# A change to a kernel

A Trainium2 kernel in raw Bass. Each change is traced through the code before it is run; then its result is given, and at the end why.

## The inputs

The reference program's inputs, by name, type and shape:

~~~text
x: float32 [64, 32, 512]
itok_B_0_15: int32 [64]
itok_B_6_15: int32 [64]
itok_Bx16_0_63: int32 [64, 16]
itok_B_207_1644: int32 [64]
L0_cond_weights: float32 [16, 32, 32]
L1_cond_base_weight: float32 [512, 512]
L1_cond_base_bias: float32 [512]
L1_cond_lora_A_w: float32 [32, 16, 512]
L1_cond_lora_B_w: float32 [32, 512, 16]
L2_cond_Wq: float32 [4096, 512]
L2_cond_Wk: float32 [1024, 512]
L2_cond_Wv: float32 [1024, 512]
L2_cond_Wo: float32 [512, 4096]
L2_cond_q_norm_w: float32 [128]
L2_cond_k_norm_w: float32 [128]
L2_cond_k_cache: float32 [64, 32, 8, 128]
L2_cond_v_cache: float32 [64, 32, 8, 128]
L3_cond_weights: float32 [16, 32, 32]
~~~

## The kernel

This version passes the check below. Parts that the changes do not touch are left out, as marked.

~~~python
from contextlib import ExitStack
import concourse.bass as bass
import numpy as np
from concourse import mybir
F32 = mybir.dt.float32
F32R = mybir.dt.float32r
I32 = mybir.dt.int32
ALU = mybir.AluOpType
ACT = mybir.ActivationFunctionType
B, C, T = 64, 32, 512
D, HQ, HK = 128, 32, 8
REP = HQ // HK
PAGES, PSIZE, NPP = 64, 32, 16
L = NPP * PSIZE
RANK, LORAS = 16, 32
CONDS = 16
P = 128
BT = P // C
# ... lines 19 to 24 stand in the diff
NU = B * HK
SPLIT_AT = 5
SPLIT_LAG = 4
FIRST_AT = {8: 0, 13: 1}
LAG = 3
# ... lines 30 to 36 stand in the diff
NEG = -1e30
TWO_PI = 2.0 * np.pi
C1 = 6.28125
C2 = float(np.float32(1.93500518798828125e-3))
C3 = float(np.float32(TWO_PI - 6.28125 - 1.93500518798828125e-3))
ROUND = 1.5 * 2.0 ** 23
PI_IN = float(np.nextafter(np.float32(np.pi), np.float32(0)))
def ge(eng, sem, val):
    if not isinstance(val, int) or val > 0:
        eng.wait_ge(sem, val)
def build(nc, x, cond_row, id_row, bt_row, idx_pages, seq_tok, seq_all, w0, w3, wb, bias,
# ... lines 48 to 50 left out
    with ctx:
        def sb(name, shape, dt=F32):
            return ctx.enter_context(nc.sbuf_tensor(name, shape, dt))
# ... lines 54 to 57 left out
        qkT_d = nc.dram_tensor("qkT_d", (B, D, QKB, P), F32, kind="Internal").ap()
# ... lines 59 to 62 left out
        regA = sb("regA", [P, HQ * T])
        x2T_hi, x2T_lo = (rounded(f"x2T_{part}", atA, i * HC * NT * P, HC * NT * P)[:, :].rearrange("p (c n) -> p c n", c=HC)
                          for i, part in enumerate(("hi", "lo")))
        WSZ = H2 * T
        wo_hi, wo_lo = (rounded(f"wo_{part}", atA, i * WSZ, WSZ)[:, :] for i, part in enumerate(("hi", "lo")))
        wo_raw = regA[:, WSZ:2 * WSZ]
        KSZ, VSZ, OSZ = (NPP + 1) * HK * PSIZE, 4 * HK * D, VB * D
        KV = KSZ + VSZ + OSZ
        atK = -(-nc.sbuf_base // 32) * 32
        regK = sb("regK", [P, 2 * KV])
        k_sb = [regK[:, i * KV:i * KV + KSZ].rearrange("p (s h t) -> p s h t", s=NPP + 1, h=HK) for i in range(2)]
# ... lines 74 to 78 left out
        o3_parts = [rounded(f"o3_{part}", atK, KV + (2 + i) * H2 * P, H2 * P)[:, :] for i, part in enumerate(("hi", "lo"))]
        tabs = regK[:, KV:KV + 4 * NT * D].rearrange("p (k t d) -> p k t d", k=4, t=NT)
        at = [0]
        def inK(n):
            at[0] += n
            assert at[0] <= 2 * KV
            return regK[:, at[0] - n:at[0]]
        x2_sb = [inK(T) for _ in range(4)]
        wb_lo = rounded("wb_lo", atK, at[0], HC * T)[:, :]
        wb_sb = inK(HC * T)
        x_sb = [inK(T) for _ in range(4)]
        x1_sb = [inK(T) for _ in range(4)]
        x1T_sb = [inK(T) for _ in range(4)]
        bd0 = [inK(P) for _ in range(4)]
        a4 = [inK(BT * HC * RANK).rearrange("p (c n) -> p c n", c=HC) for _ in range(4)]
        b4 = [inK(T) for _ in range(4)]
# ... lines 95 to 101 stand in the diff
        def inC(n):
            at[0] += n
            assert at[0] <= CSZ
            return regC[:, at[0] - n:at[0]]
        def parts(name, n):
            at[0] += n
            assert at[0] <= CSZ
            return rounded(name, atC, at[0] - n, n)[:, :]
        w_hi = [parts(f"w_hi{i}", HC * T) for i in range(2)]
        w_raw = [regC[:, at[0] + i * HC * T:at[0] + (i + 1) * HC * T] for i in range(2)]
        w_lo = [parts(f"w_lo{i}", HC * T) for i in range(2)]
        t12 = [inC(T) for _ in range(4)]
        t1_sb = [t12[i].rearrange("p (h d) -> p h d", h=4) for i in range(2)]
        t2_sb = [t12[2 + i].rearrange("p (h d) -> p h d", h=4) for i in range(2)]
        trig = [regC[:, 4 * HC * T + i * NT * (D // 2):4 * HC * T + (i + 1) * NT * (D // 2)] for i in range(2)]
        wb_hi = rounded("wb_hi", atC, 4 * HC * T, HC * T)[:, :]
        qr_sb = [inC(T) for _ in range(4)]
        x1T_hi, x1T_lo = ([rounded(f"x1T_{part}{i}", atC, at[0] - 2 * T + (2 * k + i) * T, T)[:, :] for i in range(2)]
                          for k, part in enumerate(("hi", "lo")))
        st_sb = [inC(T) for _ in range(2)]
        sq_sb = inC(T)
        qn_sb = qr_sb[0].rearrange("p (k d) -> p k d", k=4)[:, 0:2, :]
        hmask = qr_sb[0][0:BT * RANK, 2 * P:3 * P]
        invf, seqi = qr_sb[0][:, 3 * P:3 * P + D // 2], qr_sb[0][:, 3 * P + D // 2:4 * P].bitcast(I32)
        idxi = qr_sb[1][:, 0:B * 4].bitcast(I32)
# ... lines 127 to 148 stand in the diff
        rowc = sb("rowc", [P, 1])
        seqt = sb("seqt", [P, NT], I32)
        pos = sb("pos", [P, NT])
        seqf = sb("seqf", [P, B])
        HD = D // 2
        ang, turns, red = (regK[:, KV + (i + 4) * NT * HD:KV + (i + 5) * NT * HD] for i in range(3))
# ... lines 155 to 161 stand in the diff
        ss = sb("ss", [P, 4, 4])
        sd = sb("sd", [P, 4, 4])
        rstd = sb("rstd", [P, 4, 4])
        epsc = sb("epsc", [P, 1])
        nmx = sb("nmx", [P, 4])
        rs = sb("rs", [P, 4])
        rinv = sb("rinv", [P, 4])
        warm = sb("warm", [P, 2])
        hold = sb("hold", [P, 4])
        S = [ctx.enter_context(nc.psum_tensor(f"S{i}", [P, 1024], F32)) for i in range(2)]
        bank4 = [ctx.enter_context(nc.psum_tensor(f"bank{i}", [P, 512], F32)) for i in range(4, 8)]
        bank = [S[0][:, 0:512], S[0][:, 512:1024], S[1][:, 0:512], S[1][:, 512:1024]] + [b[:, :] for b in bank4]
        pT, oP, yP = bank[4:6], bank[6], bank[7]
        S0 = 512 - 9 * PSIZE
        scores = [S[i][:, S0:S0 + KW] for i in range(2)]
# ... lines 177 to 183 left out
        s_ones, s_zero, s_zero3 = sem("s_ones"), sem("s_zero"), sem("s_zero3")
# ... lines 185 to 194 left out
        s_khi, s_klo = sem("s_khi"), sem("s_klo")
# ... lines 196 to 198 left out
        s_rot, s_qr, s_tq, s_qT = sem("s_rot"), sem("s_qr"), sem("s_tq"), sem("s_qT")
# ... lines 200 to 202 left out
        s_k = [sem(f"s_k{i}") for i in range(2)]
        s_v = [sem(f"s_v{i}") for i in range(2)]
        s_vs = [sem(f"s_vs{i}") for i in range(2)]
        s_qhi, s_qp = sem("s_qhi"), sem("s_qp")
        s_mask, s_qk, s_mx, s_exp, s_ri, s_p = (sem(f"s_{x}") for x in ("mask", "qk", "mx", "exp", "ri", "p"))
        s_ta, s_tb, s_evA, s_evB = sem("s_ta"), sem("s_tb"), sem("s_evA"), sem("s_evB")
        s_pv, s_po = sem("s_pv"), sem("s_po")
        s_ohi, s_oev, s_ost, s_ostst = sem("s_ohi"), sem("s_oev"), sem("s_ost"), sem("s_ostst")
        s_wo, s_x2r, s_x2y, s_x2yst = sem("s_wo"), sem("s_x2r"), sem("s_x2y"), sem("s_x2yst")
        s_o3 = [sem(f"s_o3{i}") for i in range(2)]
        s_xy = [sem(f"s_xy{i}") for i in range(2)]
        s_o3hi, s_o3lo, s_wo3, s_x3 = sem("s_o3hi"), sem("s_o3lo"), sem("s_wo3"), sem("s_x3")
        s_bd3 = [sem(f"s_bd3{i}") for i in range(2)]
        s_l3, s_out, s_outst = sem("s_l3"), sem("s_out"), sem("s_outst")
        LATE = 16 * 10
        KLOAD = 16 * (NPP + 2)
# ... lines 219 to 231 stand in the diff
                i, j, t = tile(i, j)
                sp.dma_start(x_sb[j], x[bass.ds(t, 1)].rearrange("a p n -> p (a n)")).then_inc(s_xin[j], 16)
            def load_b(i, j):
                i, j, t = tile(i, j)
                _, rows = nc.values_load_multi_w_load_instructions(
                    ids[0:1, bass.ds(t * BT, BT)], engines=SP, min_val=0, max_val=LORAS - 1)
                for b in range(BT):
                    sp.dma_start(b4[j][b * RANK:(b + 1) * RANK, :],
                                 lora_b[bass.ds(rows[b], 1)].rearrange("a r n -> r (a n)")).then_inc(s_bin[j], 16)
            for j in range(2):
                load_x(0, j)
# ... lines 243 to 266 left out
            for dst, src in ((seqt[:], seq_tok), (invf, invf_c), (rowc[:], row_c), (qn_sb[:, 0, :], qn), (qn_sb[:, 1, :], kn),
                             (btab[:], bt_row), (iota[:], iota_c), (seqi, seq_all), (idxi, idx_pages), (w3_sb[:], w3)):
                sp.dma_start(dst, src).then_inc(s_late, 16)
            sp.wait_ge(s_late, LATE)
            for j in range(VB):
                for t in range(NT):
                    sp.wait_ge(s_vc, j * NT + t + 1)
                    sp.dma_start(v_d[:, t * P:(t + 1) * P, j, :].rearrange("r p d -> p r d"),
                                 st_sb[t % 2].rearrange("p (r d) -> p r d", r=REP)).then_inc(s_vst[t % 2], 16)
                sp.wait_ge(s_vp, (j + 1) * NT)
                sp.wait_ge(s_w, 16 * (2 + j))
                sp.dma_start(w_raw[j], wqk[j].rearrange("p c n -> p (c n)")).then_inc(s_w, 16)
            def load_pages(b, par, first=0, count=NPP):
                _, pages = nc.values_load_multi_w_load_instructions(
                    btab[0:1, bass.ds(b * NPP + first, count)], engines=SP, min_val=0, max_val=PAGES - 1)
                for n in range(count):
                    sp.dma_start(k_sb[par][:, first + n, :, :].rearrange("p h t -> p (h t)"),
                                 kT_cache[bass.ds(pages[n], 1)].rearrange("a p n -> p (a n)")).then_inc(s_k[par], 16)
            def load_own(b, par):
                sp.dma_start(k_sb[par][:, NPP, :, :].rearrange("p h t -> p (h t)"),
                             qkT_d[bass.ds(b, 1), :, HK:QKB, :].rearrange("a p e n -> p (a e n)")).then_inc(s_k[par], 16)
                sp.dma_start(q_sb[par][:, :],
                             qkT_d[bass.ds(b, 1), :, 0:HK, :].rearrange("a p e n -> p (a e n)")).then_inc(s_k[par], 16)
            def load_own_v(b, par):
                for r in range(REP):
                    sp.dma_start(vo_sb[par][r * C:(r + 1) * C, :],
                                 v_d[r, bass.ds(b * C, C), :, :].rearrange("p j d -> p (j d)")).then_inc(s_vs[par], 16)
            sp.wait_ge(s_x2T, NT)
            for j in range(4):
                sp.wait_ge(s_x2st[j], 16 * (NT // 4))
            load_pages(0, 0)
            def store_qk(e, t):
                sp.wait_ge(s_qT, e * NT + t + 1)
                sp.dma_start(qkT_d[t * BT:(t + 1) * BT, :, bass.ds(e, 1), :].rearrange("b p a n -> p b (a n)"),
# ... lines 301 to 304 left out
                    for t in range(NT):
                        store_qk(e, t)
                        if t == NT - LAG:
                            sp.dma_start(w_raw[k],
                                         wqk[bass.ds(e + 2, 1)].rearrange("a p c n -> p (a c n)")).then_inc(s_w, 16)
            for t in range(NT):
                store_qk(QKB - 2, t)
            for t in range(NT):
                store_qk(QKB - 1, t)
                if t == 2:
                    for j in range(2):
                        sp.wait_ge(s_vst[j], 16 * VB * NT // 2)
                    sp.wait_ge(s_qst[0], 16 * ((QKB - 1) * NT // 2 + 1))
                    load_own(0, 0)
                    load_own_v(0, 0)
                if 4 <= t < 12:
                    load_pages(1, 1, (t - 4) * 2, 2)
            load_own(1, 1)
            load_own_v(1, 1)
            for j in range(2):
                sp.wait_ge(s_qst[j], 16 * QKB * NT // 2)
            sp.dma_start(wo_raw, wo[0]).then_inc(s_wo_in, 16)
            def group(g, first, last):
# ... lines 328 to 334 stand in the diff
                        sp.wait_ge(s_po, g * (2 * BT) + 2 * (k + 1))
                        load_own_v(b, k % 2)
                    sp.wait_ge(s_ost, g * BT + (k + 1))
# ... lines 338 to 344 stand in the diff
                        sp.wait_ge(s_x2y, g)
                        sp.dma_start(x2_d[bass.ds(g - 1, 1)].rearrange("a p n -> p (a n)"), x2r).then_inc(s_x2yst, 16)
                    if k == 1:
                        ge(sp, s_x2yst, g * 16)
                        sp.dma_start(x2r, x2_d[bass.ds(g, 1)].rearrange("a p n -> p (a n)")).then_inc(s_x2r, 16)
            group(0, True, False)
            with sp.Fori(1, NT - 1) as g:
# ... lines 352 to 358 stand in the diff
                sp.dma_start(o3_raw[i], oT_d[bass.ds(g, 1)].rearrange("a p b n -> p (a b n)")).then_inc(s_o3[i], 16)
            def load_xy(g, i):
                sp.dma_start(xy[i], x2_d[bass.ds(g, 1)].rearrange("a p n -> p (a n)")).then_inc(s_xy[i], 16)
            def store_out(g, i):
                sp.wait_ge(s_out, g + 1)
                sp.dma_start(out[bass.ds(g, 1)].rearrange("a p n -> p (a n)"), xy[i]).then_inc(s_outst, 16)
            for i in range(2):
                load_o(i, i)
            sp.wait_ge(s_x2y, NT)
            sp.dma_start(x2_d[NT - 1], x2r).then_inc(s_x2yst, 16)
# ... lines 369 to 371 left out
            sp.wait_ge(s_ostst, 16 * B)
# ... lines 373 to 390 left out
        def _(pool):
# ... lines 392 to 394 left out
            def pick(i, j):
                ge(pool, s_hmm, i * 4 - 3 + j)
                _, rows = nc.values_load_multi_w_load_instructions(
                    ids[0:1, bass.ds(i * 16 + 4 * j, BT)], engines=PL, min_val=0, max_val=LORAS - 1)
# ... lines 399 to 403 left out
                pick(0, j)
            with pool.Fori(1, NT // 4) as i:
                for j in range(4):
                    pick(i, j)
            pool.wait_ge(s_x2T, NT)
            for j in range(4):
                pool.wait_ge(s_x2st[j], 16 * (NT // 4))
            def next_idx(b, k):
                nc.gpsimd.tensor_copy(idx[k][:], idx_all[:, bass.ds(b * 4, 4)]).then_inc(s_idx, 1)
            def gather_v(k, par, m):
# ... lines 414 to 421 stand in the diff
            next_idx(2, 2)
            pool.wait_ge(s_idx, 2)
            for m in range(4):
                gather_v(0, 0, m)
            def add_halves(e, t):
                pool.wait_ge(s_rot, e * NT + t + 1)
                ge(pool, s_tq, e * NT + t - 3)
                qv = qr_sb[t % 4].rearrange("p (h d) -> p h d", h=4)
                for lo, hi in ((0, HD), (HD, 0)):
                    nc.gpsimd.tensor_tensor(qv[:, :, lo:lo + HD], t1_sb[t % 2][:, :, lo:lo + HD],
                                            t2_sb[t % 2][:, :, hi:hi + HD], ALU.add).then_inc(s_qr, 1)
            for t in range(NT):
                add_halves(0, t)
# ... lines 435 to 456 stand in the diff
                        b = g * BT + (k + 2)
                        pool.wait_ge(s_idx, b + 1)
                        pool.wait_ge(s_po, g * (2 * BT) + 2 * (k + 1))
                        next_idx(b + 1, (k + 3) % 4)
# ... lines 461 to 471 stand in the diff
                step(0, u)
                if 2 <= u < 6:
                    gather_v(1, 1, u - 2)
            with pool.Fori(0, NT - 1) as g:
                for u in range(ROT, UG):
                    step(g, u)
                for u in range(ROT):
                    step(g + 1, u)
            for u in range(ROT, UG):
                step(NT - 1, u)
            pool.wait_ge(s_po, NU // 4)
# ... lines 483 to 485 left out
        def _(act):
            def pick(dst, table, tile, done):
                _, cs = nc.values_load_multi_w_load_instructions(
                    cond[0:1, bass.ds(tile * BT, BT)], engines=[mybir.EngineType.Activation], min_val=0, max_val=CONDS - 1)
                for b in range(BT):
                    at = slice(b * C, (b + 1) * C)
                    nc.scalar.copy(dst[at, at], table[at, bass.ds(cs[b], 1), :].rearrange("p a d -> p (a d)")).then_inc(done, 1)
            def x1_turned(i, j):
                i, j, t = tile(i, j)
                act.wait_ge(s_tx1, t + 1)
                nc.scalar.copy(x1T_sb[j], bank[4]).then_inc(s_x1T, 1)
                act.wait_ge(s_x1T, t + 1)
                nc.scalar.copy(x1T_hi[j % 2], x1T_sb[j]).then_inc(s_x1hi, 1)
# ... lines 499 to 501 left out
            def x2_turned(i, j):
                i, j, t = tile(i, j)
                act.wait_ge(s_tx2, t + 1)
                nc.scalar.copy(x2T_hi[:, :, bass.ds(t * P, P)],
                               bank[6 + j % 2].rearrange("p (c n) -> p c n", c=HC)).then_inc(s_x2T, 1)
                act.dma_start(x2_d[bass.ds(t, 1)].rearrange("a p n -> p (a n)"), x2_sb[j]).then_inc(s_x2st[j], 16)
            def split_w(block, k, c):
                if c == 0:
                    act.wait_ge(s_w, 16 * block + 16)
                at = slice(c * T, (c + 1) * T)
                nc.scalar.copy(w_hi[k][:, at], w_raw[k][:, at]).then_inc(s_whi, 1)
# ... lines 513 to 523 left out
            for dst, src in ((ident[:], ident_c), (hmask, hmask_c)):
                act.dma_start(dst, src).then_inc(s_const, 16)
            act.wait_ge(s_warm, 1)
            nc.scalar.copy(warm[:, 1:2], warm[:, 0:1])
# ... lines 528 to 534 left out
            for c in range(HC):
                nc.scalar.copy(wb_hi[:, c * T:(c + 1) * T], wb_sb[:, c * T:(c + 1) * T]).then_inc(s_wbhi, 1)
# ... lines 537 to 541 left out
            for j in range(VB):
                for t in range(NT):
                    u = j * NT + t
                    act.wait_ge(s_vp, u + 1)
                    ge(act, s_vst[t % 2], 16 * (u // 2))
                    nc.scalar.copy(st_sb[t % 2], bank[t % 4]).then_inc(s_vc, 1)
# ... lines 548 to 561 left out
            def evac(e, t):
                act.wait_ge(s_tq, e * NT + t + 1)
                ge(act, s_qst[t % 2], e * 128 + 16 * (t // 2))
                nc.scalar.copy(st_sb[t % 2].rearrange("p (b h s) -> p h b s", b=BT, h=4),
# ... lines 566 to 575 left out
                    squares(*ahead(e, t))
                    evac(e, t)
                    if 0 <= t - SPLIT_AT < HC:
                        split_w(e + (VB + 1), 1 - k, t - SPLIT_AT)
            block_qk(0, 0)
            with act.Fori(0, QKB // 2 - 1) as ee:
                block_qk(ee * 2 + 1, 1)
                block_qk(ee * 2 + 2, 0)
            def split_k(n, u, pair):
                b, h = u // HK % 2, u % HK
                if h == 0:
# ... lines 587 to 592 stand in the diff
                nc.scalar.activation(p, p, ACT.Exp, bias=nmx[:, u % 4:u % 4 + 1],
                                     scale=-1.0, accum_out=rs[:, u % 4:u % 4 + 1]).then_inc(s_exp, 1)
            def out_heads(g, u):
                q = (u - 4) // 4
                act.wait_ge(s_po, g * HK + (q + 1))
                if q % 2 == 0:
                    if q == 0:
                        ge(act, s_wo, g)
                    b = q // 2
                    nc.scalar.copy(oT_hi.rearrange("p (r n) -> p r n", n=P)[:, :, b * C:(b + 1) * C],
                                   oP.rearrange("p (r s) -> p r s", s=C)).then_inc(s_ohi, 1)
                else:
                    ge(act, s_ostst, g * (16 * BT) + 16 * (q // 2))
                    nc.scalar.copy(o_st, oP).then_inc(s_ost, 1)
            def split_wo(half, h, raw):
                if h == 0:
                    act.wait_ge(s_wo_in, 16 * half + 16)
                at = slice(h * T, (h + 1) * T)
                nc.scalar.copy(wo_hi[:, at], raw[:, at]).then_inc(s_wohi, 1)
            def step(g, u):
# ... lines 613 to 618 stand in the diff
                        exps(n + 2, u + 2)
                    if not (fixed and n == 0):
                        out_heads(g, u)
                act.wait_ge(s_ta, n + 1)
                ge(act, s_pv, n - 1)
                nc.scalar.copy(pT_sb[u % 2], pT[u % 2]).then_inc(s_evA, 1)
                if u % 4 == 3:
                    act.wait_ge(s_tb, g * HK + (u // 4 + 1))
                    ge(act, s_po, g * HK + u // 4)
                    for r in range(4):
                        rows = slice(r * C, (r + 1) * C)
                        last = nc.scalar.copy(pTo_sb[rows, r * P:(r + 1) * P], pT[0][rows, 0:P])
                    last.then_inc(s_evB, 1)
                if u % 4 and not (fixed and n + 2 >= NU):
                    exps(n + 2, u + 2)
            for t in range(NT):
# ... lines 635 to 640 stand in the diff
                if t == NT - 1:
                    exps(0, 0)
                    split_k(2, 2, 0)
                evac(QKB - 1, t)
            exps(1, 1)
# ... lines 646 to 652 stand in the diff
            with act.Fori(0, NT - 1) as g:
                for u in range(ROT, UG):
                    step(g, u)
                for u in range(ROT):
                    step(g + 1, u)
            for u in range(ROT, UG):
                step(NT - 1, u)
            out_heads(NT - 1, UG)
            def high(g, i):
                act.wait_ge(s_o3[i], (g - i) * 8 + 16)
                ge(act, s_wo3, g - 1)
                nc.scalar.copy(o3_hi[i].rearrange("p (r b s) -> p b r s", b=BT, s=C),
                               o3_raw[i].rearrange("p (b r s) -> p b r s", b=BT, s=C)).then_inc(s_o3hi, 1)
                ge(act, s_l3, g - 1)
# ... lines 667 to 678 left out
        def _(dve):
# ... lines 680 to 688 left out
            def x1_low(i, j):
                i, j, t = tile(i, j)
                dve.wait_ge(s_x1hi, t + 1)
                nc.vector.tensor_tensor(x1T_lo[j % 2], x1T_sb[j], x1T_hi[j % 2].bitcast(F32), ALU.subtract).then_inc(s_x1lo, 1)
            def own_rank(i, j):
                i, j, t = tile(i, j)
                dve.wait_ge(s_hmm, t + 1)
                nc.vector.tensor_tensor(hT[j][0:BT * RANK, :], bank[5][0:BT * RANK, 0:P], hmask, ALU.mult).then_inc(s_hT, 1)
            def add1(i, j):
                i, j, t = tile(i, j)
                dve.wait_ge(s_mm1, t + 1)
                ge(dve, s_x2st[j], i * 16)
                nc.vector.tensor_tensor(x2_sb[j], bank[2 + j % 2], x1_sb[j], ALU.add).then_inc(s_x2, 1)
            def x2_low(i, j):
                i, j, t = tile(i, j)
                at = bass.ds(t * P, P)
                dve.wait_ge(s_x2T, t + 1)
                nc.vector.tensor_tensor(x2T_lo[:, :, at], bank[6 + j % 2].rearrange("p (c n) -> p c n", c=HC),
                                        x2T_hi[:, :, at].bitcast(F32), ALU.subtract).then_inc(s_x2lo, 1)
            def split_w(block, k, c):
                dve.wait_ge(s_whi, block * HC + (c + 1))
                at = slice(c * T, (c + 1) * T)
                nc.vector.tensor_tensor(w_lo[k][:, at], w_raw[k][:, at], w_hi[k][:, at].bitcast(F32), ALU.subtract)\
                    .then_inc(s_wlo, 1)
            nc.vector.memset(warm[:], 0.0).then_inc(s_warm, 1)
            for j in range(4):
                nc.vector.memset(bd0[j], 0.0).then_inc(s_zero, 1)
                nc.vector.memset(hT[j][BT * RANK:BT * RANK + 1, :], 1.0).then_inc(s_ones, 1)
# ... lines 717 to 732 left out
            for c in range(HC):
                dve.wait_ge(s_wbhi, c + 1)
                at = slice(c * T, (c + 1) * T)
                nc.vector.tensor_tensor(wb_lo[:, at], wb_sb[:, at], wb_hi[:, at].bitcast(F32), ALU.subtract).then_inc(s_wblo, 1)
# ... lines 737 to 746 left out
            link(nc.vector.tensor_tensor(a3, pos[:, :].unsqueeze(2).to_broadcast([P, NT, HD]),
                                         invf[:, :].unsqueeze(1).to_broadcast([P, NT, HD]), ALU.mult))
            for k, turn in ((0, 0.0), (1, 0.25)):
                link(nc.vector.tensor_scalar(red, ang, 1.0 / TWO_PI, turn, ALU.mult, ALU.add))
                link(nc.vector.tensor_scalar(turns, red, ROUND, None, ALU.add))
                link(nc.vector.tensor_scalar(turns, turns, ROUND, None, ALU.subtract))
                link(nc.vector.scalar_tensor_tensor(out=red, in0=turns, scalar=-C1, in1=ang, op0=ALU.mult, op1=ALU.add))
                link(nc.vector.scalar_tensor_tensor(out=red, in0=turns, scalar=-C2, in1=red, op0=ALU.mult, op1=ALU.add))
                link(nc.vector.scalar_tensor_tensor(out=red, in0=turns, scalar=-C3, in1=red, op0=ALU.mult, op1=ALU.add))
# ... lines 756 to 760 left out
            for i in range(2):
                nc.vector.memset(mask[i][:, L:KW], 0.0)
            nc.vector.tensor_copy(seqf[:], seqi)
            nc.vector.memset(idx_all[:, B * 4:], 0.0)
            nc.vector.tensor_scalar(idx_all[:, 0:B * 4], idxi, float(PSIZE), rowc[:], ALU.mult, ALU.add).then_inc(s_idx0, 1)
            dve.wait_ge(s_sin, 2)
            sin3, cos3 = (trig[k].rearrange("p (t f) -> p t f", t=NT) for k in range(2))
            for k in range(2):
                for half, sign in ((0, 1.0), (HD, -1.0)):
                    w = qn_sb[:, k, half:half + HD].unsqueeze(1).to_broadcast([P, NT, HD])
                    nc.vector.tensor_tensor(tabs[:, 2 * k, :, half:half + HD], cos3, w, ALU.mult)
                    last = nc.vector.scalar_tensor_tensor(out=tabs[:, 2 * k + 1, :, half:half + HD], in0=sin3, scalar=sign,
                                                          in1=w, op0=ALU.mult, op1=ALU.mult)
            link(last)
            nc.vector.memset(epsc[:], EPS).then_inc(s_tab, 1)
            def rotate(e, t, k):
                n = e * NT + t
                dve.wait_ge(s_sd, n + 1)
                nc.vector.reciprocal(rstd[:, t % 4, :], sd[:, t % 4, :]).then_inc(s_rstd, 1)
                ge(dve, s_qr, n * 2 - 2)
                dve.wait_ge(s_rstd, n + 1)
                for m, dst in ((0, t1_sb), (1, t2_sb)):
                    for h in range(4):
                        last = nc.vector.scalar_tensor_tensor(
                            out=dst[t % 2][:, h, :], in0=bank[t % 4][:, h * D:(h + 1) * D], scalar=rstd[:, t % 4, h:h + 1],
                            in1=tabs[:, 2 * k + m, t, :], op0=ALU.mult, op1=ALU.mult)
                last.then_inc(s_rot, 1)
            def block_qk(e, buf, table):
                for t in range(NT):
# ... lines 790 to 795 stand in the diff
            def make_mask(b, par):
                nc.vector.tensor_scalar(mask[par][:, 0:L], iota[:], seqf[:, bass.ds(b, 1)], NEG, ALU.is_ge, ALU.mult)\
                    .then_inc(s_mask, 1)
# ... lines 799 to 805 stand in the diff
                dve.wait_ge(s_qk, n + 1)
                nc.vector.memset(hold[:, u % 4:u % 4 + 1], 0.0)
                nc.vector.tensor_tensor_reduce(
                    out=p_sb[u % 4], in0=scores[u % 2], in1=mask[u // HK % 2][:], scale=-SCALE, scalar=3e38,
                    op0=ALU.add, op1=ALU.min, accum_out=nmx[:, u % 4:u % 4 + 1]).then_inc(s_mx, 1)
            def inverse(n, u):
                dve.wait_ge(s_exp, n + 1)
                nc.vector.reciprocal(rinv[:, u % 4:u % 4 + 1], rs[:, u % 4:u % 4 + 1]).then_inc(s_ri, 1)
            def normalise(n, u):
                dve.wait_ge(s_ri, n + 1)
                p, j = p_sb[u % 4], u % 4
                nc.vector.tensor_scalar(po_sb[u // 4 % 2][:, j * C:(j + 1) * C], p[:, L:KW], rinv[:, j:j + 1], None, ALU.mult)
                nc.vector.tensor_scalar(p[:, 0:L], p[:, 0:L], rinv[:, j:j + 1], None, ALU.mult).then_inc(s_p, 1)
            def out_low(g, b):
                dve.wait_ge(s_ohi, g * BT + (b + 1))
                at = slice(b * C, (b + 1) * C)
                nc.vector.tensor_tensor(oT_lo.rearrange("p (r n) -> p r n", n=P)[:, :, at], oP.rearrange("p (r s) -> p r s", s=C),
                                        oT_hi.rearrange("p (r n) -> p r n", n=P)[:, :, at].bitcast(F32), ALU.subtract)\
                    .then_inc(s_oev, 1)
            def residual(g):
                dve.wait_ge(s_wo, g + 1)
                dve.wait_ge(s_x2r, g * 16 + 16)
                nc.vector.tensor_tensor(x2r, yP, x2r, ALU.add).then_inc(s_x2y, 1)
            def split_wo(half, h, lo, raw):
                dve.wait_ge(s_wohi, half * H2 + h + 1)
                at = slice(h * T, (h + 1) * T)
                nc.vector.tensor_tensor(lo[:, at], raw[:, at], wo_hi[:, at].bitcast(F32), ALU.subtract).then_inc(s_wolo, 1)
            def step(g, u, before):
                n = g * UG + u
                fixed = isinstance(n, int)
                if u % HK == 3 and not (fixed and n + HK >= NU):
                    make_mask(g * BT + (u // HK + 1), (u // HK + 1) % 2)
                if not (fixed and n + 1 >= NU):
                    inverse(n + 1, u + 1)
                if not (fixed and n + 2 >= NU):
                    masked_max(n + 2, u + 2, g * BT + (u + 2) // HK)
# ... lines 842 to 847 stand in the diff
                if before is not None and u == 6:
                    residual(before)
            block_qk(0, 0, 0)
            with dve.Fori(0, HK // 2 - 1) as ee:
                block_qk(ee * 2 + 1, 1, 0)
                block_qk(ee * 2 + 2, 0, 0)
            block_qk(HK - 1, 1, 0)
            block_qk(HK, 0, 1)
            block_qk(HK + 1, None, 1)
            split_k(1, 1)
            for u in range(2):
# ... lines 859 to 869 left out
            with dve.Fori(0, NT - 1) as g:
                for u in range(ROT, UG):
# ... lines 872 to 874 left out
            for u in range(ROT, UG):
                step(NT - 1, u, None)
            def low(g, i):
                dve.wait_ge(s_o3hi, g + 1)
                nc.vector.tensor_tensor(o3_lo[i].rearrange("p (r b s) -> p b r s", b=BT, s=C),
                                        o3_raw[i].rearrange("p (b r s) -> p b r s", b=BT, s=C),
                                        o3_hi[i].rearrange("p (r b s) -> p b r s", b=BT, s=C).bitcast(F32), ALU.subtract)\
# ... lines 882 to 904 left out
        def _(pe):
            def transposes(dst, src):
                for c in range(4):
                    last = nc.tensor.transpose(dst[:, c * P:(c + 1) * P], src[:, c * P:(c + 1) * P], ident[:])
                return last
            def mix0(i, j):
# ... lines 911 to 913 left out
                ge(pe, s_x1, t - 1)
                nc.tensor.matmul(bank[j % 2], bd0[j], x_sb[j], start=True, stop=True).then_inc(s_mm0, 1)
            def turn1(i, j):
                i, j, t = tile(i, j)
                pe.wait_ge(s_x1, t + 1)
                ge(pe, s_x1T, t)
                transposes(bank[4], x1_sb[j]).then_inc(s_tx1, 1)
            def base(i, j):
# ... lines 922 to 924 left out
                ge(pe, s_hT, t)
# ... lines 926 to 930 left out
                for c in range(HC):
                    rows, cols = slice(c * P, (c + 1) * P), slice(c * T, (c + 1) * T)
                    for m, (a, w) in enumerate(((x1T_hi, wb_hi), (x1T_hi, wb_lo), (x1T_lo, wb_hi))):
# ... lines 934 to 940 left out
            def turn2(i, j):
                i, j, t = tile(i, j)
                pe.wait_ge(s_x2, t + 1)
                ge(pe, s_x2lo, t - 1)
# ... lines 945 to 958 left out
            pe.wait_ge(s_ones, 4)
# ... lines 960 to 968 left out
            def project(t, k):
                for c in range(HC):
                    rows, cols = slice(t * P, (t + 1) * P), slice(c * T, (c + 1) * T)
                    for m, (a, w) in enumerate(((x2T_hi, w_hi), (x2T_hi, w_lo), (x2T_lo, w_hi))):
# ... lines 973 to 975 left out
            for j in range(VB):
                pe.wait_ge(s_wlo, (j + 1) * HC)
                for t in range(NT):
                    if j == 0:
                        pe.wait_ge(s_x2lo, t + 1)
                    ge(pe, s_vc, j * NT + t - 3)
                    project(t, j).then_inc(s_vp, 1)
            def project_qk(e, t, k):
                if t == 0:
                    pe.wait_ge(s_wlo, e * HC + (VB + 1) * HC)
                ge(pe, s_rot, e * NT + t - 3)
                project(t, k).then_inc(s_pj, 1)
            def turn_qk(e, t):
                pe.wait_ge(s_qr, e * (2 * NT) + 2 * t + 2)
                ge(pe, s_qT, e * NT + t - 1)
                transposes(bank[4 + t % 2], qr_sb[t % 4]).then_inc(s_tq, 1)
            def block_qk(e, k, last):
                for t in range(NT):
                    if t + LAG < NT:
                        project_qk(e, t + LAG, k)
                    elif not last:
# ... lines 997 to 1012 stand in the diff
                pe.wait_ge(s_p, n + 1)
                ge(pe, s_evA, n - 1)
                transposes(pT[u % 2], p_sb[u % 4]).then_inc(s_ta, 1)
                if u % 4 == 3:
                    pe.wait_ge(s_evA, n)
                    nc.tensor.transpose(pT[0][:, 0:P], po_sb[u // 4 % 2], ident[:]).then_inc(s_tb, 1)
            def values(g, u):
                n = g * UG + u
                b, j = u // HK % 2, u % 4
                if u % HK == 0:
                    pair = g * 2 + u // (2 * HK)
                    pe.wait_ge(s_v[b], pair * 64 + 64)
                    ge(pe, s_ost, g * BT + u // HK)
# ... lines 1026 to 1033 left out
                if j == 3:
# ... lines 1035 to 1037 left out
                    at = u // 4 % 2 * D
                    nc.tensor.matmul(oP, vo_sb[b][:, at:at + D], pTo_sb, start=False, stop=True).then_inc(s_po, 1)
            def split_product(dst, o, w, h, first, last):
                rows, cols = slice(h * P, (h + 1) * P), slice(h * T, (h + 1) * T)
                for m, (a, c) in enumerate(((0, 0), (0, 1), (1, 0))):
                    done = nc.tensor.matmul(dst, o[a][:, rows], w[c][:, cols], start=(first and m == 0), stop=(last and m == 2))
                return done
            def out_proj(g, h0, h1):
                if h0 == 0:
                    pe.wait_ge(s_oev, g * BT + BT)
                    pe.wait_ge(s_wolo, H2)
                for h in range(h0, h1):
                    last = split_product(yP, (oT_hi, oT_lo), (wo_hi, wo_lo), h, h == 0, h == H2 - 1)
                if h1 == H2:
                    last.then_inc(s_wo, 1)
            def step(g, u, before):
# ... lines 1054 to 1060 stand in the diff
                if u in WO_AT and WO_AT[u] < H2 and of is not None:
                    out_proj(of, WO_AT[u], WO_AT[(u + 1) % UG])
                if u > 0:
                    values(g, u - 1)
                elif not (fixed and n == 0):
                    values(g - 1, UG - 1)
                if u % 4 == 0:
                    turn_p(g, u)
            pe.wait_ge(s_vc, VB * NT)
            for t in range(LAG):
                project_qk(0, t, 0)
            block_qk(0, 0, False)
            with pe.Fori(0, QKB // 2 - 1) as ee:
# ... lines 1074 to 1080 stand in the diff
            with pe.Fori(0, NT - 1) as g:
                for u in range(ROT, UG):
                    step(g, u, None)
                for u in range(ROT):
                    step(g + 1, u, g)
            for u in range(ROT, UG):
                step(NT - 1, u, None)
            values(NT - 1, UG - 1)
            out_proj(NT - 1, WO_AT[0], H2)
            def out_proj3(g, i, first):
                pe.wait_ge(s_o3lo, g + 1)
                ge(pe, s_x3, g - 1)
# ... lines 1093 to 1109 left out
def kernel(x, itok_B_0_15, itok_B_6_15, itok_Bx16_0_63, itok_B_207_1644, L0_cond_weights, L1_cond_base_weight,
# ... lines 1111 to 1120 left out
    arrays = {
        "x": np.asarray(x).reshape(NT, P, T),
        "cond_row": np.asarray(itok_B_0_15).reshape(1, B),
        "id_row": np.asarray(itok_B_6_15).reshape(1, B),
        "bt_row": bt.reshape(1, B * NPP),
        "idx_pages": np.repeat(bt.reshape(B, 4, 4).transpose(2, 0, 1).reshape(4, B * 4), PSIZE, axis=0),
        "seq_tok": seq.reshape(NT, BT)[:, of_row].T,
        "seq_all": np.repeat(seq.reshape(1, B), P, axis=0),
# ... lines 1129 to 1139 left out
        "kT_cache": np.asarray(L2_cond_k_cache).transpose(0, 3, 2, 1).reshape(PAGES, D, HK * PSIZE),
        "v_cache": np.asarray(L2_cond_v_cache).reshape(PAGES * PSIZE, HK * D),
# ... lines 1142 to 1153 left out
    return np.asarray(r.results[0]["out"]).reshape(B, C, T)
~~~

## The check

Each version is built for the chip and then run in the instruction-level simulator with its race detector on. The run must end, and the outputs must be finite and agree with the reference within bounds. A version can fail by a data race, a semaphore race, a deadlock, NaN or inf, wrong values, a read of memory that it has not written, or a refusal by the build. The simulator fills memory that was never written with NaN and refuses most reads of bytes that still belong to an earlier tile.

## Change 1, to the kernel above

~~~diff
--- before.py
+++ after.py
@@ -19,6 +19,7 @@
 NT = B // BT
 HC = T // P
 KW = (NPP + 1) * PSIZE
+HW = 4 * P
 QKB = HQ // 4 + HK // 4
 VB = HK // 4
 UG = BT * HK
@@ -30,7 +31,6 @@
 ROT = 24
 H2 = HQ // 2
 WO_AT = {UG - 2: 0, UG - 1: 2, 0: 4, 1: 6, 2: 8, 3: 11, 4: 14, 5: H2}
-LOW = 11
 WO_SPLIT = 8
 SCALE = 1.0 / float(np.sqrt(D))
 EPS = 1e-6
@@ -95,7 +95,8 @@
         hT = [inK(P) for _ in range(4)]
         w0_sb = inK(CONDS * C).rearrange("p (k d) -> p k d", k=CONDS)
         la_sb = inK(LORAS * HC * RANK).rearrange("p (k n) -> p k n", k=LORAS)
-        CSZ = 27 * T + KW + 2 * P
+        ids = inK(B)[0:1, :].bitcast(I32)
+        CSZ = 30 * T + 224
         atC = -(-nc.sbuf_base // 32) * 32
         regC = sb("regC", [P, CSZ])
         at[0] = 0
@@ -127,22 +128,27 @@
         at[0] = 0
         q_sb = [inC(HK * P) for _ in range(2)]
         oT_hi = parts("oT_hi", H2 * P)
-        q_hi, q_lo = [parts("q_hi0", P)], [parts("q_lo0", P)]
-        k_hi, k_lo = zip(*([parts(f"{name}{i}", KW) for name in ("k_hi", "k_lo")] for i in range(2)))
+        q_hi, q_lo = [parts("q_hi0", HW)], [parts("q_lo0", HW)]
+        k_hi = [parts("k_hi0", KW)]
+        po_sb = [inC(P) for _ in range(2)]
+        assert at[0] <= 12 * T
+        at[0] = 12 * T
+        k_lo = [None, parts("k_lo1", KW)]
+        k_hi.append(parts("k_hi1", KW))
+        q_hi.append(parts("q_hi1", HW))
+        q_lo.append(parts("q_lo1", HW))
         o_st = inC(T)
         x2r = inC(T)
-        po_sb = [inC(P) for _ in range(2)]
         p_next = [inC(KW) for _ in range(3)]
         pT_sb = [inC(L) for _ in range(2)]
         pTo_sb = inC(4 * P)
         oT_lo = parts("oT_lo", H2 * P)
-        at[0] = 27 * T
+        assert at[0] <= CSZ - 2 * KW
+        at[0] = CSZ - 2 * KW
         p_sb = [inC(KW)] + p_next
-        q_hi.append(parts("q_hi1", P))
-        q_lo.append(parts("q_lo1", P))
+        k_lo[0] = parts("k_lo0", KW)
         o3_hi, o3_lo = ((y, x) for x, y in zip((oT_hi, oT_lo), o3_parts))
         xy = [o_st, x2r]
-        ones = sb("ones", [P, P])
         mask = [sb(f"mask{i}", [P, KW]) for i in range(2)]
         ident = sb("ident", [P, P])
         iota = sb("iota", [P, L])
@@ -155,7 +161,6 @@
         idx_all = sb("idx_all", [P, (B + 1) * 4], I32)
         idx = [sb(f"idx{i}", [P, 4], I32) for i in range(4)]
         cond = sb("cond", [1, B], I32)
-        ids = sb("ids", [1, B], I32)
         btab = sb("btab", [1, B * NPP], I32)
         w3_sb = sb("w3_sb", [P, CONDS, C])
         bd3 = [pT_sb[i][:, 0:P] for i in range(2)]
@@ -219,13 +224,10 @@
         block = ctx.enter_context(nc.Block())
         def tile(i, j):
             return i + j // 4, j % 4, i * 4 + j
-        def k_low(engine, b, h, u, slots):
-            lo, hi = (k[u % 2].rearrange("p (s t) -> p s t", t=PSIZE)[:, slots, :] for k in (k_lo, k_hi))
-            return engine.tensor_tensor(lo, k_sb[b][:, slots, h, :], hi.bitcast(F32), ALU.subtract)
         @block.sync
         def _(sp):
             SP = [mybir.EngineType.SP]
-            for dst, src in ((cond[:], cond_row), (ids[:], id_row)):
+            for dst, src in ((cond[:], cond_row), (ids, id_row)):
                 sp.dma_start(dst, src).then_inc(s_ids, 16)
             sp.dma_start(w0_sb, w0).then_inc(s_w0, 16)
             def load_x(i, j):
@@ -328,7 +330,7 @@
                 for k in range(BT):
                     b = g * BT + (k + 2)
                     if not (last and k >= 2):
-                        sp.wait_ge(s_qp, g * UG + HK * (k + 1))
+                        sp.wait_ge(s_qp, g * (2 * BT) + 2 * (k + 1))
                         load_own(b, k % 2)
                         sp.wait_ge(s_klo, g * UG + HK * (k + 1))
                         load_pages(b, k % 2)
@@ -338,7 +340,7 @@
                     sp.dma_start(oT_d[bass.ds(g, 1), :, k, :].rearrange("a p n -> p (a n)"), o_st).then_inc(s_ostst, 16)
                     if last and k == 2:
                         sp.wait_ge(s_klo, NU - HK)
-                        sp.wait_ge(s_qp, NU - HK)
+                        sp.wait_ge(s_qp, (NU - HK) // 4)
                         sp.wait_ge(s_po, NU // 4 - 2)
                         sp.dma_start(wo3_raw, wo[1]).then_inc(s_wo_in, 16)
                     if k == 0 and not first:
@@ -352,7 +354,7 @@
                 group(g, False, False)
             group(NT - 1, False, True)
             sp.wait_ge(s_klo, NU)
-            sp.wait_ge(s_qp, NU)
+            sp.wait_ge(s_qp, NU // 4)
             sp.wait_ge(s_po, NU // 4)
             sp.wait_ge(s_ostst, 16 * 3 * BT)
             def load_o(g, i):
@@ -414,8 +416,6 @@
                 nc.gpsimd.indirect_dma_start(
                     out=v_sb[par][:, m, :], out_offset=None, in_=v_cache,
                     in_offset=bass.IndirectOffsetOnAxis(ap=idx[k][:, m:m + 1], axis=0)).then_inc(s_v[par], 16)
-            nc.gpsimd.memset(ones[:], 1.0).then_inc(s_ones, 1)
-            pool.wait_ge(s_ones, 5)
             pool.wait_ge(s_idx0, 1)
             next_idx(0, 0)
             next_idx(1, 1)
@@ -435,22 +435,8 @@
             with pool.Fori(1, QKB - 1) as e:
                 for t in range(NT):
                     add_halves(e, t)
-            def split_q(n, u, pair):
-                b, h = u // HK % 2, u % HK
-                if h == 0:
-                    pool.wait_ge(s_k[b], pair * KLOAD + KLOAD)
-                ge(pool, s_qk, n - 1)
-                q = q_sb[b][:, h * P:(h + 1) * P]
-                nc.gpsimd.tensor_tensor(q_hi[u % 2], q, ones[:], ALU.mult).then_inc(s_qhi, 1)
-                pool.wait_ge(s_qhi, n + 1)
-                nc.gpsimd.tensor_tensor(q_lo[u % 2], q, q_hi[u % 2].bitcast(F32), ALU.subtract)
-                pool.wait_ge(s_khi, n + 1)
-                k_low(nc.gpsimd, b, h, u, slice(LOW, NPP + 1)).then_inc(s_qp, 1)
             def step(g, u):
-                n = g * UG + u
-                fixed = isinstance(n, int)
-                if not (fixed and n + 4 >= NU):
-                    split_q(n + 4, u + 4, g * 2 + (u + 4) // (2 * HK))
+                fixed = isinstance(g, int)
                 k, m = (u - 10) // HK, (u - 10) % HK
                 if m < 4 and not (fixed and not 2 <= g * BT + k + 2 < B):
                     if m == 0:
@@ -461,11 +447,6 @@
                     gather_v((k + 2) % 4, k % 2, m)
             for t in range(NT):
                 add_halves(QKB - 1, t)
-                if t in (NT - 4, NT - 2):
-                    u = (t - (NT - 4)) // 2
-                    split_q(u, u, 0)
-            for u in range(2, 4):
-                split_q(u, u, 0)
             pool.wait_ge(s_tq, QKB * NT)
             nc.gpsimd.memset(pTo_sb, 0.0).then_inc(s_ones, 1)
             for u in range(ROT):
@@ -587,6 +568,12 @@
                     act.wait_ge(s_k[b], pair * KLOAD + KLOAD)
                 ge(act, s_qk, n - 1)
                 nc.scalar.copy(k_hi[u % 2].rearrange("p (s t) -> p s t", t=PSIZE), k_sb[b][:, :, h, :]).then_inc(s_khi, 1)
+            def split_q(m, u, pair):
+                b, h = u // HK % 2, u % HK
+                if h == 0:
+                    act.wait_ge(s_k[b], pair * KLOAD + KLOAD)
+                ge(act, s_qk, m * 4 - 4)
+                nc.scalar.copy(q_hi[u // 4 % 2], q_sb[b][:, h * P:h * P + HW]).then_inc(s_qhi, 1)
             def exps(n, u):
                 act.wait_ge(s_mx, n + 1)
                 p = p_sb[u % 4]
@@ -613,6 +600,8 @@
                 n = g * UG + u
                 fixed = isinstance(n, int)
                 if not (fixed and n + 4 >= NU):
+                    if u % 4 == 0:
+                        split_q(g * (UG // 4) + (u // 4 + 1), u + 4, g * 2 + (u + 4) // (2 * HK))
                     split_k(n + 4, u + 4, g * 2 + (u + 4) // (2 * HK))
                 if u % 4 == 0:
                     if not (fixed and n + 2 >= NU):
@@ -635,6 +624,8 @@
                 if t + LAG < NT:
                     squares(QKB - 1, t + LAG)
                 if t in FIRST_AT:
+                    if FIRST_AT[t] == 0:
+                        split_q(0, 0, 0)
                     split_k(FIRST_AT[t], FIRST_AT[t], 0)
                 if t == NT - LAG:
                     nc.scalar.activation(warm[:, 1:2], warm[:, 0:1], ACT.Exp)
@@ -646,7 +637,7 @@
             split_k(3, 3, 0)
             for u in range(ROT):
                 if u == 3:
-                    act.wait_ge(s_ones, 6)
+                    act.wait_ge(s_ones, 5)
                 step(0, u)
                 if 0 <= u - WO_SPLIT < H2:
                     split_wo(0, u - WO_SPLIT, wo_raw)
@@ -790,6 +781,7 @@
                     rotate(e, t, table)
                     if buf is None and t == NT - 4:
                         make_mask(0, 0)
+                        split_q(0, 0)
                         split_k(0, 0)
                     if 0 <= t - SPLIT_AT - SPLIT_LAG < HC and buf is not None:
                         split_w(e + (VB + 1), 1 - buf, t - SPLIT_AT - SPLIT_LAG)
@@ -799,7 +791,13 @@
             def split_k(n, u):
                 b, h = u // HK % 2, u % HK
                 dve.wait_ge(s_khi, n + 1)
-                k_low(nc.vector, b, h, u, slice(0, LOW)).then_inc(s_klo, 1)
+                lo, hi = (k[u % 2].rearrange("p (s t) -> p s t", t=PSIZE) for k in (k_lo, k_hi))
+                nc.vector.tensor_tensor(lo, k_sb[b][:, :, h, :], hi.bitcast(F32), ALU.subtract).then_inc(s_klo, 1)
+            def split_q(m, u):
+                b, h, i = u // HK % 2, u % HK, u // 4 % 2
+                dve.wait_ge(s_qhi, m + 1)
+                nc.vector.tensor_tensor(q_lo[i], q_sb[b][:, h * P:h * P + HW], q_hi[i].bitcast(F32), ALU.subtract)\
+                    .then_inc(s_qp, 1)
             def masked_max(n, u, b):
                 if u % HK == 0:
                     dve.wait_ge(s_mask, b + 1)
@@ -842,6 +840,8 @@
                 if not (fixed and n + 1 >= NU):
                     normalise(n + 1, u + 1)
                 if not (fixed and n + 4 >= NU):
+                    if u % 4 == 0:
+                        split_q(g * (UG // 4) + (u // 4 + 1), u + 4)
                     split_k(n + 4, u + 4)
                 if u % HK == 4:
                     out_low(g, u // HK)
@@ -997,16 +997,18 @@
                         project_qk(e + 1, t + LAG - NT, 1 - k)
                     turn_qk(e, t)
                     if last and t == NT - LAG:
-                        score(0, 0)
-            def score(n, u):
+                        score(0, 0, 0)
+            def score(n, u, m):
                 pe.wait_ge(s_klo, n + 1)
-                pe.wait_ge(s_qp, n + 1)
+                if u % 4 == 0:
+                    pe.wait_ge(s_qp, m + 1)
                 ge(pe, s_mx, n - 1)
+                head = slice(u % 4 * P, (u % 4 + 1) * P)
                 halves = (slice(0, 9 * PSIZE), slice(9 * PSIZE, KW))
-                for m, (q, k) in enumerate(((q_hi, k_hi), (q_hi, k_lo), (q_lo, k_hi))):
+                for i, (q, k) in enumerate(((q_hi, k_hi), (q_hi, k_lo), (q_lo, k_hi))):
                     for at in halves:
-                        last = nc.tensor.matmul(scores[u % 2][:, at], q[u % 2], k[u % 2][:, at],
-                                                start=(m == 0), stop=(m == 2))
+                        last = nc.tensor.matmul(scores[u % 2][:, at], q[u // 4 % 2][:, head], k[u % 2][:, at],
+                                                start=(i == 0), stop=(i == 2))
                 last.then_inc(s_qk, 1)
             def turn_p(g, u):
                 n = g * UG + u
@@ -1054,7 +1056,7 @@
                 n = g * UG + u
                 fixed = isinstance(n, int)
                 if not (fixed and n + 2 >= NU):
-                    score(n + 2, u + 2)
+                    score(n + 2, u + 2, g * (UG // 4) + (u + 2) // 4)
                 if u % 4:
                     turn_p(g, u)
                 of = g if u >= UG - 2 else before
@@ -1074,7 +1076,7 @@
                 block_qk(ee * 2 + 1, 1, False)
                 block_qk(ee * 2 + 2, 0, False)
             block_qk(QKB - 1, 1, True)
-            score(1, 1)
+            score(1, 1, 0)
             pe.wait_ge(s_qT, QKB * NT)
             for u in range(ROT):
                 step(0, u, None)
~~~

### Trace

1. The hunks in order.
 - Constants: `HW = 4 * P` = 512 is added and `LOW` removed.
 - regK: `ids` moves to the end of the `inK` run. `CSZ` becomes 30*512+224 = 15584 (was 14624).
 - regC attention layout: `q_hi/q_lo` grow to 512 columns. `k_lo`, `k_hi`, `po_sb`, `o_st`, `x2r`, `p_next`, `pT_sb`, `pTo_sb`, `oT_lo` and `p_sb[0]` move, and `ones` goes.
 - `k_low` is removed, and the `ids` DMA gets a new destination.
 - SP: `s_qp` waits are counted in fours.
 - Pool: the `ones` memset and `split_q` go; `fixed` tests `g`.
 - ACT: new `split_q`, `s_qhi`; `s_ones` 6 becomes 5.
 - DVE: whole-width `split_k`, new `split_q`, `s_qp`.
 - PE: `score` takes `m` and slices a head out of `q_hi/q_lo`.

2. SBUF space, with 32-byte rounding.
 - regA 65536, regK 17408*4 = 69632, regC 62336, masks 4352, ident 512, iota 2048: 204416.
 - rowc, seqt, pos, seqf 416; idx_all 1056, idx 128, cond 256, btab 4096, w3_sb 2048: 212416.
 - ss, sd, rstd 192 and six small ones 192: 212800.
 - The Trainium skill's SBUF page gives about 208 KiB usable, 212992. It fits on the printed allocations; lines 54-57 and 59-62 are left out, so a small doubt remains.

3. `ids` in regK. The `inK` run is 2048 (x2), 4096 (wb), 6144, 8192, 10240, 10752, 11776 (a4), 13824 (b4), 14336 (hT), 14848 (w0), 16896 (la), then `ids` to 16960, under 17408. `tabs` ends at 8704+8192 = 16896, so it does not touch `ids`. The later owner is `v_sb[1]`, gathered only after Pool's picks and its `s_x2T` wait. Closed.

4. Old owners of regC, from the unchanged lines:
 - w_hi 0..4096
 - w_raw/w_lo 4096..8192
 - t12 8192..10240
 - qr_sb 10240..12288
 - st_sb[0] 12288..12800, st_sb[1] 12800..13312
 - sq_sb to 13824

 New owners:
 - q_sb 0..2048, oT_hi to 4096
 - q_hi0 to 4608, q_lo0 to 5120, k_hi0 to 5664, po_sb to 5920
 - then from 6144: k_lo1 to 6688, k_hi1 to 7232, q_hi1 to 7744, q_lo1 to 8256
 - o_st to 8768, x2r to 9280, p_next to 10912, pT_sb to 11936
 - pTo_sb 11936..12448, oT_lo to 14496
 - p_sb[0] to 15040, k_lo0 to 15584

 The assert `at[0] <= CSZ - 2 * KW` holds with equality, 14496. No bounds fault.

5. First units during block 9. `split_q(0, 0, 0)` at t = 8 writes 4096..4608, the block-8 half (`k` = 0) of w_lo. Block 8's projections precede block 9's on PE, and ACT has already passed `squares(QKB - 1, 11)`. `k_lo0` and `p_sb[0]` lie above 13824, outside every earlier buffer. `split_k(1, 1, 0)` at t = 13 writes k_hi1 6688..7232 in w_lo1: does PE still read it? The last projection is tile 15, and ACT ran `squares(QKB - 1, 15)` at t = 12, which consumes that projection's bank. The body of `squares` is left out; its input can only come from that finished projection. Closed.

6. Counts.
 - ACT `split_q` m waits `s_qk` ≥ 4m-4. The previous user of buffer m%2 is m-2, whose last unit 4m-5 brings `s_qk` to 4m-4. Correct.
 - `score(n, u, m)` at u%4 == 0 waits `s_qp` ≥ m+1. For step (0,2): m = 1, u = 4. For the last, n = 508: m = 127, `s_qp` 128 = NU//4. DVE increments 1 + 127 times.
 - SP waits 2(k+1) for batch k, two fours per eight heads. Right.
 - At t = 13 PE's `score(0, 0, 0)` needs DVE's split at t = 12, which needs ACT's at t = 8. No cycle.
 - `s_ones`: four DVE increments plus Pool's pTo memset make 5, matching ACT's wait.

7. Operands. `q_sb[b][:, h*P:h*P+HW]` with h 0 or 4 gives 0..512 or 512..1024 of 1024 columns. ACT copying to the rounded type and DVE subtracting are the forms already used for k. The stationary slice is 128 columns. Legal.

8. The moved `pTo_sb`. Pool runs `pool.wait_ge(s_tq, QKB * NT)` and then `nc.gpsimd.memset(pTo_sb, 0.0)` over 11936..12448. Columns 11936..12288 are qr_sb[3], and every transpose out of qr is done at `s_tq` = 160. Columns 12288..12448 are the first 160 of `st_sb[0]`. In the old layout pTo lay at 10464..10976, wholly in qr, where that wait was sufficient. Does anything now order the memset after st_sb[0]'s last use?

9. Users of st_sb[0]: `evac(QKB - 1, t)` for even t writes `st_sb[t % 2]`, and SP's `store_qk` DMA reads it. The last is t = 14. What does `s_tq` = 160 imply? PE's `turn_qk(9, 15)` waits `s_qr` ≥ 288+30+2 = 320 and `ge(pe, s_qT, e * NT + t - 1)`, 144+14 = 158. Going by SP's `s_qT` wait of `e * NT + t + 1`, 158 means evacuation of tile 13, not tile 14. `s_qr` 320 comes from Pool's `add_halves(9, 15)`, which waits `s_rot` 160 and `s_tq` 156; DVE's `rotate` waits `s_sd` 160, from ACT's squares issued at t = 12. None of these reaches ACT's t = 14.

10. Other edges into Pool: PE's `score(0, 0, 0)` waits `s_klo` 1 and `s_qp` 1, both from DVE at t = 12. Pool's own queue after `add_halves` holds only the `s_tq` wait; the removed Pool `split_q` calls waited on `s_khi` and the K loads, not on evacuation of tile 14 either. So evac(9, 14) and its store DMA are unordered with the memset.

 By hand: evac(9, 14) waits `s_tq` ≥ 159 and `s_qst[0]` ≥ 9*128+112, the store of tile 12. PE needs only tile 13's evacuation to turn tile 15, so Pool may clear 12288..12448 while ACT writes it or while the DMA for tile 14 reads it. If ACT writes last, pTo's zeros are also lost, since evB fills only the diagonal blocks.

11. The rest. `oT_lo` 12448..14496 also covers st, as its old place 10976..13024 did; its ordering passes through lines left out, so nothing is claimed. q_lo1's tail 8192..8256 lies in t1, but DVE writes it in `step(0, 0)` after the `s_qk` of `score(2, 2, 0)`, and PE issues that after `turn_qk(9, 15)` saw `s_qr` 320. p_next and pT_sb follow PE's end of block 9 the same way.

12. Weighing. Space is tight but adds up; counts and operands hold. The certain fault is pTo_sb's clear overlapping st_sb[0], with no edge on any schedule from tile 14's evacuation and store to Pool's memset. Wrong values could follow, but the detector should meet the unordered access first. Forecast: a data race in SBUF.

Verdict before the run: it fails with a data race (chance of passing: 5 in 100).

### Result

The version failed with a data race.

~~~text
RaceCondition: Single-core race (core 0)
WRITE(regC) without proper synchronization with prior op READ(regC) that updates s_qst0 to 1280, but this WRITE only waited on s_qst0 >= 1248. The prior op is SDMA packets on HWDGE queue of SP (qSPDynamicHW) engines 0,1,2,3,4,5,6,7,8,9,10,11,12,13,14,15 (#339 on engine 0).
Prior Instruction I-1771 :  SP DMACopy wait:S[s_qT]>=159 out=[dt.float32@qkT_d_set+9176192:[[1280, 128], [163840, 4], [1, 128]]] in=[dt.float32@regC_set+12288:[[15584, 128], [128, 4], [1, 128]]] queue=qSPDynamicHW mode=Copy oob_is_err=True cce_op=AluOpType.bypass single_packet=False ant_dge_precooked=True  update:S[s_qst0]+=16
Current Instruction I-5336 :  PL Memset wait:S[s_tq]>=160 out=[dt.float32@regC_set+11936:[[15584, 128], [1, 512]]] mode=Const constant=0  update:S[s_ones]++1
~~~

## Trying a fix

Steps 8 to 10 found it: I-5336 clears 11936..12448 after `s_tq` 160, while I-1771, tile 14's store, reads from 12288 until `s_qst0` is 1280. Pool must wait for that. Separately, `s_qp` no longer covers `k_sb`, so `load_own` needs `s_klo` first.

~~~diff
--- before.py
+++ after.py
@@ -332,6 +332,6 @@
                     if not (last and k >= 2):
                         sp.wait_ge(s_qp, g * (2 * BT) + 2 * (k + 1))
+                        sp.wait_ge(s_klo, g * UG + HK * (k + 1))
                         load_own(b, k % 2)
-                        sp.wait_ge(s_klo, g * UG + HK * (k + 1))
                         load_pages(b, k % 2)
                         sp.wait_ge(s_po, g * (2 * BT) + 2 * (k + 1))
@@ -449,4 +449,5 @@
                 add_halves(QKB - 1, t)
             pool.wait_ge(s_tq, QKB * NT)
+            pool.wait_ge(s_qst[0], 16 * QKB * NT // 2)
             nc.gpsimd.memset(pTo_sb, 0.0).then_inc(s_ones, 1)
             for u in range(ROT):
~~~

The 80 even-tile stores bring `s_qst[0]` to 1280, and none depends on this memset, so the wait ends. ACT's `s_ones` wait comes later. The `s_klo` wait now keeps slot `NPP` until heads 5 to 7 are split; it only moves up one line. Counts stay the same. The remaining risk is another moved buffer, mainly `oT_lo`, whose ordering rests partly on left-out lines. Chance of passing: 84 in 100.

The patched version passed the check.

The pass confirms that both waits end and no further race is met; it was not run on a chip. The `s_qst[0]` wait cures the reported fault; the `s_klo` move was not tested alone. "until heads 5 to 7 are split" misses head 4: `split_q` precedes `split_k` of unit 4. The query load now waits for `s_klo` too, more than `q_sb` needs; splitting `load_own` would keep its earlier release.

## Why change 1 failed

The deciding rule is from the code and the message: an engine's write over bytes that a DMA reads must be ordered behind that DMA's completion. Before the change `pTo_sb` lay at 10464..10976, inside `qr_sb`, whose last readers `s_tq` counts.

The own-page load is the reverse case, a DMA's write after engines' reads: its slot of `k_sb` is free only after its last split. Pool's `k_low` used to read that slot before incrementing `s_qp`.

A chip is exposed too: the Trainium skill's architecture page calls unsynchronised concurrent access a real hazard, and zeros could enter `qkT_d`; not run.

The trace in hindsight. Steps 8 to 10 decided it, down to tile 14's store. One clause of step 10 is false: that the removed Pool `split_q` calls did not wait on tile 14's evacuation. `split_q(2, 2, 0)` waited `s_khi` 3, which ACT's `split_k(2, 2, 0)` gives at t = 15, behind `evac(QKB - 1, 14)` in ACT's in-order queue. That wait covered the evacuation, though not its store.

Step 6 stops short at the SP wait: "two fours per eight heads. Right." The count is right, but the step does not ask what the wait still protects. `s_qp` 2 comes from `split_q` in DVE's `step(0, 0)`, before `split_k` of units 4 to 7 reads `k_sb[0]`, yet `load_own(2, 0)` could then overwrite its own-page slot, ahead of the `s_klo` wait. Step 12's "counts and operands hold" repeats the miss. This second race is read from the code; no message names it.

Step 2's space doubt is settled: the build succeeded. Step 11's `oT_lo`, resting on left-out lines, keeps its place in the patched version, which passed.

To carry over. When a relayout moves a buffer across another's old bytes, check that the first writer's wait covers every last user of each buffer overlapped, stores included. When a semaphore's increment moves to a smaller instruction, recheck every load it released.
